# A change to a kernel

A Trainium2 kernel in raw Bass. Each change is traced through the code before it is run; then its result is given, and at the end why.

## The inputs

From the reference program:

~~~python
kernel_name = 'mk_flamingo_gated_d4_seqx_r8_39d388'
~~~

The reference program's inputs, by name, type and shape:

~~~text
x: float32 [32, 64, 128]
ctx_768: float32 [32, 64, 96]
g_xattn: float32 [4]
g_ffn: float32 [4]
L0_xattn_Wq: float32 [128, 128]
L0_xattn_bq: float32 [128]
L0_xattn_Wk: float32 [96, 128]
L0_xattn_bk: float32 [128]
L0_xattn_Wv: float32 [96, 128]
L0_xattn_bv: float32 [128]
L0_ffn_w_gate: float32 [512, 128]
L0_ffn_w_up: float32 [512, 128]
L0_ffn_w_down: float32 [128, 512]
L1_xattn_ln1_g: float32 [128]
L1_xattn_ln1_b: float32 [128]
L1_xattn_ln2_g: float32 [96]
L1_xattn_ln2_b: float32 [96]
L1_xattn_Wq: float32 [128, 128]
L1_xattn_bq: float32 [128]
L1_xattn_Wk: float32 [96, 128]
L1_xattn_bk: float32 [128]
L1_xattn_Wv: float32 [96, 128]
L1_xattn_bv: float32 [128]
L1_xattn_Wo: float32 [128, 128]
L1_xattn_bo: float32 [128]
L1_ffn_gate_w: float32 [16, 128]
L1_ffn_w1: float32 [16, 128, 128]
L1_ffn_w2: float32 [16, 128, 128]
L1_ffn_shared_gu: float32 [256, 128]
L1_ffn_shared_down: float32 [128, 128]
L2_xattn_Wq: float32 [128, 128]
L2_xattn_Wk: float32 [96, 128]
L2_xattn_Wv: float32 [96, 128]
L2_xattn_Wo: float32 [128, 128]
L2_xattn_bo: float32 [128]
L2_ffn_w_gate: float32 [128, 8]
L2_ffn_w1: float32 [8, 128, 256]
L2_ffn_w3: float32 [8, 128, 256]
L2_ffn_w2: float32 [8, 256, 128]
L3_xattn_w_q: float32 [128, 128]
L3_xattn_b_q: float32 [128]
L3_xattn_w_k: float32 [96, 128]
L3_xattn_b_k: float32 [128]
L3_xattn_w_v: float32 [96, 128]
L3_xattn_b_v: float32 [128]
L3_xattn_w_o: float32 [128, 128]
L3_xattn_b_o: float32 [128]
L3_ffn_Wg: float32 [8, 128]
L3_ffn_W1: float32 [8, 352, 128]
L3_ffn_W2: float32 [8, 352, 128]
L3_ffn_W3: float32 [8, 128, 352]
~~~

## The kernel

This version passes the check below. Parts that the changes do not touch are left out, as marked.

~~~python
from contextlib import ExitStack
import numpy as np
import concourse.bass as bass
from concourse import mybir
F32 = mybir.dt.float32
BF16 = mybir.dt.bfloat16
F32R = mybir.dt.float32r
U32 = mybir.dt.uint32
I32 = mybir.dt.int32
ALU = mybir.AluOpType
ACT = mybir.ActivationFunctionType
AX = mybir.AxisListType
P = 128
SEQS, LEN, DIM = 32, 64, 128
CTX = 96
TILES = SEQS * LEN // P
GROUPS = TILES // 4
EPS = 1e-5
HEADS, HEAD = 16, 8
INNER = 512
ROUND = 1.5 * 2.0 ** 23
FAR = -1.0e30
HIGH_BITS = 0xFFFFF000
ATT_DEPTH = 8
QFF_DEPTH = 6
C_IDENT, C_HEAD, C_VALUE, C_SEQ, C_IOTA, C_END = 0, 128, 132, 260, 388, 404
def constants():
    c = np.zeros((P, C_END), np.float32)
    row = np.arange(P)
    c[:, C_IDENT:C_HEAD] = np.eye(P)
    c[:, C_HEAD:C_VALUE] = (row[:, None] // HEAD) % 4 == np.arange(4)[None, :]
    c[:, C_VALUE:C_SEQ] = (row[:, None] // LEN) == (row[None, :] // HEAD) % 2
    c[:, C_SEQ:C_IOTA] = np.where(row[:, None] // LEN == row[None, :] // LEN, 0.0, FAR)
    c[:, C_IOTA:C_END] = np.arange(16)[None, :]
    return c
class Tile:
    def __init__(self, pair, r, least_pair):
        self.t = pair * 2 + r
        self.par = r % 2
        self.half = pair + r // 2
        self.least = least_pair * 2 + r
def tile_steps(eng, body, depth):
    def steps(pair, least, ends):
        for r in range(2):
            def at(d, r=r):
                tile = Tile(pair, r - d, least)
                if ends and not 0 <= tile.t < TILES:
                    return None
                return tile
            body(at)
    first = (depth + 3) // 2
    for pair in range(first):
        steps(pair, pair, True)
    with eng.Fori(first, TILES // 2) as pair:
        steps(pair, first, False)
    for pair in range(TILES // 2, (TILES + depth + 1) // 2):
        steps(pair, pair, True)
def build(nc, a, out, stop_after=8):
    with ExitStack() as ctx:
        def sb(name, shape, dt=F32):
            return ctx.enter_context(nc.sbuf_tensor(name, shape, dt))
        def sem(name):
            return ctx.enter_context(nc.semaphore(name))
# ... lines 64 to 66 left out
        head_mask = const[:, C_HEAD:C_VALUE]
        value_mask = const[:, C_VALUE:C_SEQ]
        seq_mask = const[:, C_SEQ:C_IOTA]
        iota = const[:, C_IOTA:C_END]
        ident16 = sb("ident16", [P, P], BF16)
        ones = sb("ones", [P, P])
        gates = sb("gates", [P, 8])
        att_w = sb("att_w", [P, 4, 4, P])
        att_col = sb("att_col", [P, 4, 2])
# ... lines 76 to 89 left out
        xnn = sb("xnn", [P, 2, P])
        inT = sb("inT", [P, 2, 2, P])
        ctx2 = sb("ctx2", [P, 2, 2, 2, LEN])
        qT = sb("qT", [P, 2, P])
        qz = sb("qz", [P, 2, 4, P])
        kT = sb("kT", [P, 2, P])
        kx = sb("kx", [P, 2, 2, 4, LEN])
        vx = sb("vx", [P, TILES, 2, 8, 18])
        top = sb("top", [P, 2, HEADS])
        prob = sb("prob", [P, 2, HEADS * LEN])
# ... lines 100 to 103 left out
        on = sb("on", [P, 2, P])
        oT = sb("oT", [P, 2, P])
        bias_row = sb("bias_row", [P, P])
        value_col = sb("value_col", [P, 4])
# ... lines 108 to 128 left out
        xT = sb("xT", [P, TILES, P])
        v1 = xT
        gate_nat = sb("gate_nat", [16, 2, P])
        gate_w = sb("gate_w", [P, 3, 16])
# ... lines 133 to 153 left out
        ps = ctx.enter_context(nc.psum_tensor("ps", [P, 8, 512], F32))
# ... lines 155 to 158 left out
        p_qk = ps[:, 6, 0:256]
        p_v = ps[:, 7, 0:256]
        p_y = ps[:, 7, 0:P]
        setup_loaded, later_loaded = sem("setup_loaded"), sem("later_loaded")
        x_loaded, ctx_all_loaded, q_loaded = sem("x_loaded"), sem("ctx_all_loaded"), sem("q_loaded")
# ... lines 164 to 172 left out
        xnn_ready = sem("xnn_ready")
        row_done, row_copied, x_biased = sem("row_done"), sem("row_copied"), sem("x_biased")
        x_stats, ctx_stats, moe_stats = sem("x_stats"), sem("ctx_stats"), sem("moe_stats")
        in_turned, in_copied = sem("in_turned"), sem("in_copied")
        qk_projected, v_projected = sem("qk_projected"), sem("v_projected")
        qk_copied, v_copied = sem("qk_copied"), sem("v_copied")
        scored, top_ready, centered, exped = sem("scored"), sem("top_ready"), sem("centered"), sem("exped")
        p_turned, p_copied_act, p_copied_dve = sem("p_turned"), sem("p_copied_act"), sem("p_copied_dve")
        attended, sum_inverted, normed = sem("attended"), sem("sum_inverted"), sem("normed")
        o_turned, o_copied, y_done = sem("o_turned"), sem("o_copied"), sem("y_done")
        x_done = sem("x_done")
        qw_step, qw_rounded, qw_turned, qw_copied = sem("qw_step"), sem("qw_rounded"), sem("qw_turned"), sem("qw_copied")
        q_gu_ready, hs_top, hs_floor, q_stats = sem("q_gu_ready"), sem("hs_top"), sem("hs_floor"), sem("q_stats")
# ... lines 186 to 205 left out
            def __init__(self, layer, experts, shared, pieces, turned):
                self.layer, self.experts, self.shared = layer, experts, shared
                self.pieces, self.turned = pieces, turned
                self.passes = experts + shared
                self.units = 4 * len(pieces)
        MOES = {1: Moe(1, 16, 1, [(0, 128)], True),
                2: Moe(2, 8, 0, [(0, 128), (128, 128)], False),
                3: Moe(3, 8, 0, [(0, 128), (128, 128), (256, 96)], True)}
        base_units, base_passes, base_turned, base_loads = {}, {}, {}, {}
        u = p_ = tn = 0
        for L, m in MOES.items():
# ... lines 217 to 220 left out
        LOADS = {1: 2, 2: 3, 3: 7}
        def loads_of(L, n):
            return 3 if L == 1 and n == 0 else LOADS[L]
        for par in range(2):
            c = 0
# ... lines 226 to 228 left out
        def loads_until(L, n, half):
            extra = 1 if L == 1 and n.par == 0 else 0
            return (half + 1) * LOADS[L] + base_loads[L, n.par] + extra
        def x_ready(eng, sub, tile=None):
            if sub == 0:
                return
            L = (sub - 1) // 2
            if sub % 2 == 0 and L >= 1:
                eng.wait_ge(moe_used, 4 * (base_passes[L] + MOES[L].passes))
            else:
                base = {1: 0, 2: 16, 3: 32, 5: 48, 7: 64}[sub]
                eng.wait_ge(x_done, base + (TILES if tile is None else tile.t + 1))
        xn_base = {0: 0, 4: 16, 6: 32}
        x_done_base = {0: 0, 1: 16, 2: 32, 4: 48, 6: 64}
        class Att:
            def __init__(self, L):
                self.L, self.sub, self.base = L, 2 * L, 16 * L
                self.multi = L >= 2
                self.mbase = 16 * (L - 2)
                self.obase = 16 * (L - 1)
                self.scale = [1.0, P ** -0.5, HEAD ** -0.5, HEAD ** -0.5][L]
                self.p_oT, self.p_y, self.p_qk = (p_oT, p_y, p_qk) if self.multi else (ps[:, 1, 0:P], ps[:, 2, 0:P], ps[:, 3, 0:256])
        ATT = [Att(L) for L in range(4)]
        def free_again(eng, s, base, tile, lag, per=1):
            if base + per * (tile.least - lag + 1) > 0:
                eng.wait_ge(s, base + per * (tile.t - lag + 1))
        def att_sync(sp, A):
            def body(at):
                if (i := at(0)) is not None:
                    free_again(sp, in_turned, A.base, i, 2)
                    sp.dma_start(ctx_nat[:, i.par, 0:CTX], ctx_d[i.t]).then_inc(ctx_loaded[i.par], 16)
            tile_steps(sp, body, 0)
        def att_pool(pool, A):
            def body(at):
                if (i := at(0)) is not None:
                    free_again(pool, in_turned, A.base, i, 2)
                    pool.tensor_copy(ctx_nat[:, i.par, 0:CTX], ctx_all[:, i.t, :]).then_inc(ctx_placed, 1)
            tile_steps(pool, body, 0)
        def att_vector(dve, A):
            x_ready(dve, A.sub)
            if A.L == 0:
                qff_scales(dve)
                dve.wait_ge(ctx_all_loaded, 16)
            else:
                if A.L == 1:
                    dve.wait_ge(q_stats, TILES)
                else:
                    dve.wait_ge(moe_stats, 4 * (A.L - 1))
                norm_roots(dve, 0)
            dve.wait_ge(row_done, A.L + 1)
            dve.tensor_scalar(bias_row[:, :], ps[:, 7, 0:P], gates[:, A.L:A.L + 1], None, ALU.mult).then_inc(row_copied, 1)
            dve.wait_ge(row_copied, A.L + 1)
            if A.L == 1:
                second = moments[:, 2, :, 1]
                linked_ln(dve, dve.tensor_tensor(second, moments[:, 0, :, 1], rstd[:, 0, :], ALU.mult))
                linked_ln(dve, dve.tensor_tensor(second, second, rstd[:, 0, :], ALU.mult))
                norm_roots(dve, 2)
                linked_ln(dve, dve.tensor_tensor(rstd[:, 2, :], rstd[:, 2, :], rstd[:, 0, :], ALU.mult))
            def body(at):
                if A.multi and (i := at(5)) is not None:
                    dve.wait_ge(p_turned, A.base + i.t + 1)
                    free_again(dve, attended, A.base, i, 2)
                    dve.tensor_copy(probT[:, i.par, 4:8, :], ps[:, 5, :].rearrange("p (m q) -> p m q", q=P)).then_inc(p_copied_dve, 1)
                if A.L >= 1 and (i := at(7)) is not None:
                    dve.wait_ge(y_done, A.obase + i.t + 1)
                    dve.wait_ge(x_biased, A.base + i.t + 1)
                    dve.scalar_tensor_tensor(x[:, i.t, :], A.p_y, gates[:, A.L:A.L + 1], x[:, i.t, :],
                                             ALU.mult, ALU.add).then_inc(x_done, 1)
                if (i := at(0)) is not None:
                    free_again(dve, in_turned, A.base, i, 2)
                    if A.L != 1:
                        norm_tile(dve, A.sub, i)
                    else:
                        r = i.par
                        dve.tensor_scalar(xnn[:, r, :], x[:, i.t, :], moments[:, 0, i.t, 0:1], rstd[:, 2, bass.ds(i.t, 1)],
                                          ALU.subtract, ALU.mult)
                        dve.tensor_scalar(ctx_norm[:, r, 0:CTX], ctx_all[:, i.t, :], moments[:, 1, i.t, 0:1],
                                          rstd[:, 1, bass.ds(i.t, 1)], ALU.subtract, ALU.mult).then_inc(xnn_ready, 1)
                if (i := at(4)) is not None:
                    r = i.par
                    dve.wait_ge(scored, A.base + i.t + 1)
                    free_again(dve, p_turned, A.base, i, 2)
                    if A.multi:
                        sc = p_score.rearrange("p g (n k) -> p g n k", k=LEN)
                        tp = top[:, r, :].rearrange("p (g n) -> p g n", g=4)
                        dve.tensor_reduce(tp, sc, AX.X, ALU.max).then_inc(top_ready, 1)
                        dve.wait_ge(top_ready, A.base + i.t + 1)
                        dve.tensor_tensor(prob[:, r, :].rearrange("p (g n k) -> p g n k", g=4, k=LEN), sc,
                                          tp.unsqueeze(3).broadcast_to([P, 4, 4, LEN]), ALU.subtract).then_inc(centered, 1)
                    else:
                        dve.scalar_tensor_tensor(prob[:, r, 0:P], ps[:, 0, 0:P], A.scale, seq_mask, ALU.mult, ALU.add).then_inc(top_ready, 1)
                        dve.wait_ge(top_ready, A.base + i.t + 1)
                        dve.tensor_reduce(top[:, r, 0:1], prob[:, r, 0:P], AX.X, ALU.max, negate=True).then_inc(centered, 1)
                if (i := at(5)) is not None:
                    r = i.par
                    dve.wait_ge(attended, A.base + i.t + 1)
                    if A.multi:
                        for b in range(2):
                            rows = slice(LEN * b, LEN * b + LEN)
                            last = dve.reciprocal(rinv[rows, r, :].rearrange("p (m j) -> p m j", j=2), p_o[rows, :, b, 16:18])
                        last.then_inc(sum_inverted, 1)
                        free_again(dve, o_turned, A.obase, i, 2)
                        dve.wait_ge(sum_inverted, A.base + i.t + 1)
                        for b in range(2):
                            rows = slice(LEN * b, LEN * b + LEN)
                            last = dve.tensor_tensor(on[rows, r, :].rearrange("p (m j e) -> p m j e", j=2, e=HEAD),
                                                     p_o[rows, :, b, 0:16].rearrange("p m (j e) -> p m j e", j=2),
                                                     rinv[rows, r, :].rearrange("p (m j) -> p m j", j=2).unsqueeze(3)
                                                     .broadcast_to([LEN, 8, 2, HEAD]), ALU.mult)
                        last.then_inc(normed, 1)
                    else:
                        dve.reciprocal(rinv[:, r, 0:1], rsum[:, r, 0:1]).then_inc(sum_inverted, 1)
                        dve.wait_ge(sum_inverted, A.base + i.t + 1)
                        if A.L == 0:
                            dve.tensor_scalar(rgate[:, r:r + 1], rinv[:, r, 0:1], gates[:, 0:1], None, ALU.mult).then_inc(normed, 1)
                            dve.wait_ge(normed, A.base + i.t + 1)
                            dve.wait_ge(x_biased, A.base + i.t + 1)
                            dve.scalar_tensor_tensor(x[:, i.t, :], ps[:, 5, 0:P], rgate[:, r:r + 1], x[:, i.t, :],
                                                     ALU.mult, ALU.add).then_inc(x_done, 1)
                        else:
                            free_again(dve, o_turned, A.obase, i, 2)
                            dve.tensor_scalar(on[:, r, :], ps[:, 5, 0:P], rinv[:, r, 0:1], None, ALU.mult).then_inc(normed, 1)
                if (i := at(2)) is not None:
                    r = i.par
                    dve.wait_ge(v_projected, A.base + i.t + 1)
                    if A.multi:
                        for b in range(2):
                            last = dve.tensor_tensor(vx[:, i.t, b, :, 0:16], p_v[:, P * b:P * b + P].rearrange("p (m c) -> p m c", c=16),
                                                     value_mask.rearrange("p (m c) -> p m c", c=16), ALU.mult)
                        last.then_inc(v_copied, 1)
                    else:
                        dve.tensor_copy(v1[:, i.t, :], p_v[:, 0:P]).then_inc(v_copied, 1)
                if (i := at(2)) is not None:
                    dve.wait_ge(in_turned, A.base + i.t + 1)
                    dve.tensor_tensor(x[:, i.t, :], x[:, i.t, :], bias_row[:, :], ALU.add).then_inc(x_biased, 1)
                if A.L == 0 and (i := at(0)) is not None:
                    dve.bn_stats(stats[:, 1, i.t, :], ctx_all[:, i.t, :]).then_inc(ctx_stats, 1)
                if (i := at(8)) is not None:
                    dve.wait_ge(x_done, x_done_base[A.sub] + i.t + 1)
                    tile_stats(dve, i, A.base)
            tile_steps(dve, body, ATT_DEPTH)
        ln_links = [0]
        def linked_ln(dve, ins):
            ln_links[0] += 1
            ins.then_inc(ln_link, 1)
            dve.wait_ge(ln_link, ln_links[0])
        def tile_stats(dve, i, base):
            dve.bn_stats(stats[:, 0, i.t, :], x[:, i.t, :]).then_inc(x_stats, 1)
        def all_stats(dve, src):
            for t in range(TILES):
                ins = dve.bn_stats(stats[:, 0, t, :], src[:, t, :])
            linked_ln(dve, ins)
        def norm_roots(dve, first, last=None):
            last = first if last is None else last
            def linked(ins):
                linked_ln(dve, ins)
            for n in range(first, min(last, 1) + 1):
                for t in range(TILES):
                    ins = dve.bn_aggr(moments[:, n, t, :], stats[:, n, t, :])
            if first < 2:
                linked(ins)
            some = slice(first, last + 1)
            root, var, half, guess = rstd[:, some, :], nr_a[:, some, :], nr_t[:, some, :], nr_i[:, some, :]
            linked(dve.tensor_scalar(var, moments[:, some, :, 1], EPS, None, ALU.add))
            linked(dve.tensor_scalar(guess, var.bitcast(I32), 1, None, ALU.arith_shift_right))
            linked(dve.tensor_scalar(root.bitcast(I32), guess, -1.0, float(0x5F3759DF), ALU.mult, ALU.add))
            for _ in range(3):
                linked(dve.tensor_tensor(half, var, root, ALU.mult))
                linked(dve.scalar_tensor_tensor(half, half, -0.5, root, ALU.mult, ALU.mult))
                linked(dve.scalar_tensor_tensor(root, half, 1.5, root, ALU.add, ALU.mult))
        def norm_tile(dve, sub, i):
            dve.tensor_scalar(xn[:, i.par, :], x[:, i.t, :], moments[:, 0, i.t, 0:1], rstd[:, 0, bass.ds(i.t, 1)],
                              ALU.subtract, ALU.mult).then_inc(xn_ready, 1)
        def att_scalar(act, A):
            def body(at):
                if (i := at(5)) is not None:
                    act.wait_ge(p_turned, A.base + i.t + 1)
                    free_again(act, attended, A.base, i, 2)
                    if A.multi:
                        act.copy(probT[:, i.par, 0:4, :], ps[:, 4, :].rearrange("p (m q) -> p m q", q=P)).then_inc(p_copied_act, 1)
                    else:
                        act.copy(probT[:, i.par, 0, :], ps[:, 4, 0:P]).then_inc(p_copied_act, 1)
                if (i := at(1)) is not None:
                    r = i.par
                    act.wait_ge(in_turned, A.base + i.t + 1)
                    free_again(act, v_projected, A.base, i, 2)
                    if A.L == 1:
                        act.activation(inT[:, r, 0, :], p_in[:, 0:P], ACT.Identity, bias=ln_col[:, 1:2], scale=ln_col[:, 0:1])
                        act.activation(inT[:, r, 1, :], p_in[:, P:2 * P], ACT.Identity, bias=ln_col[:, 3:4],
                                       scale=ln_col[:, 2:3]).then_inc(in_copied, 1)
                    elif A.multi:
                        act.copy(inT[:, r, 0, :], p_in[:, 0:P])
                        act.copy(ctx2[:, r, :, :, :], p_in[:, P:2 * P].rearrange("p (b k) -> p b k", b=2).unsqueeze(2)
                                 .broadcast_to([P, 2, 2, LEN])).then_inc(in_copied, 1)
                    else:
                        act.copy(inT[:, r, :, :], p_in.rearrange("p (a q) -> p a q", a=2)).then_inc(in_copied, 1)
                if A.L >= 1 and (i := at(6)) is not None:
                    act.wait_ge(o_turned, A.obase + i.t + 1)
                    free_again(act, y_done, A.obase, i, 2)
                    act.copy(oT[:, i.par, :], A.p_oT).then_inc(o_copied, 1)
                if (i := at(4)) is not None:
                    r = i.par
                    act.wait_ge(centered, A.base + i.t + 1)
                    if A.multi:
                        act.activation(prob[:, r, :], prob[:, r, :], ACT.Exp, scale=A.scale).then_inc(exped, 1)
                    else:
                        free_again(act, sum_inverted, A.base, i, 2)
                        act.activation(prob[:, r, 0:P], prob[:, r, 0:P], ACT.Exp, bias=top[:, r, 0:1],
                                       accum_out=rsum[:, r, 0:1]).then_inc(exped, 1)
                if (i := at(2)) is not None:
                    r = i.par
                    act.wait_ge(qk_projected, A.base + i.t + 1)
                    free_again(act, scored, A.base, i, 2)
                    if not A.multi:
                        act.activation(qT[:, r, :], A.p_qk[:, 0:P], ACT.Identity, bias=att_col[:, A.L, 0:1])
                    if A.multi:
                        for g in range(4):
                            rows = slice(32 * g, 32 * g + 32)
                            act.activation(qz[rows, r, g, :], A.p_qk[rows, 0:P], ACT.Identity, bias=att_col[rows, A.L, 0:1])
                        for n in range(4):
                            last = act.activation(kx[:, r, :, n, :], A.p_qk[:, P:2 * P].rearrange("p (b k) -> p b k", b=2),
                                                  ACT.Identity, bias=key_bias4[:, A.L, n:n + 1], scale=head_mask[:, n:n + 1])
                        last.then_inc(qk_copied, 1)
                    else:
                        act.activation(kT[:, r, :], A.p_qk[:, P:2 * P], ACT.Identity, bias=att_col[:, A.L, 1:2]).then_inc(qk_copied, 1)
            tile_steps(act, body, ATT_DEPTH)
        def att_tensor(pe, A):
            wq, wk_, wv, wo = (att_w[:, A.L, n, :] for n in range(4))
            def body(at):
                if (i := at(5)) is not None:
                    r = i.par
                    pe.wait_ge(exped, A.base + i.t + 1)
                    free_again(pe, p_copied_act, A.base, i, 1)
                    if A.multi:
                        free_again(pe, o_copied, A.obase, i, 2)
                        free_again(pe, normed, A.base, i, 1)
                        for m in range(8):
                            last = pe.transpose(ps[:, 4 + m // 4, P * (m % 4):P * (m % 4) + P], prob[:, r, P * m:P * m + P], ident)
                    else:
                        last = pe.transpose(ps[:, 4, 0:P], prob[:, r, 0:P], ident)
                    last.then_inc(p_turned, 1)
                if A.L >= 1 and (i := at(7)) is not None:
                    pe.wait_ge(o_copied, A.obase + i.t + 1)
                    if A.multi:
                        v = at(3)
                        pe.wait_ge(v_copied, A.base + (v.t + 1 if v is not None else TILES))
                    free_again(pe, x_done, x_done_base[A.sub], i, 1)
                    pe.matmul(A.p_y, oT[:, i.par, :], wo, start=True, stop=True).then_inc(y_done, 1)
                if (i := at(1)) is not None:
                    r = i.par
                    if A.L == 1:
                        pe.wait_ge(xnn_ready, i.t + 1)
                    else:
                        pe.wait_ge(xn_ready, xn_base[A.sub] + i.t + 1)
                        if A.L == 0:
                            pe.wait_ge(ctx_loaded[r], 16 * (i.half + 1))
                        else:
                            pe.wait_ge(ctx_placed, A.mbase + i.t + 1)
                    if A.multi:
                        free_again(pe, qk_copied, A.base, i, 2)
                    free_again(pe, in_copied, A.base, i, 1)
                    pe.transpose(p_in[:, 0:P], (xnn if A.L == 1 else xn)[:, r, :], ident)
                    pe.transpose(p_in[:, P:2 * P], (ctx_norm if A.L == 1 else ctx_nat)[:, r, :], ident).then_inc(in_turned, 1)
                if A.L >= 1 and (i := at(6)) is not None:
                    pe.wait_ge(normed, A.base + i.t + 1)
                    if A.multi:
                        p = at(5)
                        pe.wait_ge(p_copied_act, A.base + (p.t + 1 if p is not None else TILES))
                    free_again(pe, o_copied, A.obase, i, 1)
                    pe.transpose(A.p_oT, on[:, i.par, :], ident).then_inc(o_turned, 1)
                def project(i):
                    r = i.par
                    n = at(1) if A.multi else i
                    pe.wait_ge(in_copied, A.base + (n.t + 1 if n is not None else TILES))
                    free_again(pe, qk_copied, A.base, i, 1)
                    pe.matmul(A.p_qk[:, 0:P], wq, inT[:, r, 0, :], start=True, stop=True)
                    keys = ctx2[:, r, :, 0, :] if A.multi else inT[:, r, 1, :]
                    pe.matmul(A.p_qk[:, P:2 * P], wk_, keys, start=True, stop=True).then_inc(qk_projected, 1)
                if not A.multi and (i := at(2)) is not None:
                    project(i)
                if (i := at(5)) is not None:
                    r = i.par
                    pe.wait_ge(p_copied_act, A.base + i.t + 1)
                    pe.wait_ge(v_copied, A.base + i.t + 1)
                    if A.multi:
                        pe.wait_ge(p_copied_dve, A.mbase + i.t + 1)
                        for m in range(8):
                            last = pe.matmul(p_o[:, m, :, :], probT[:, r, m, :], vx[:, i.t, :, m, :], start=True, stop=True)
                    else:
                        free_again(pe, x_done if A.L == 0 else normed, A.base, i, 1)
                        last = pe.matmul(ps[:, 5, 0:P], probT[:, r, 0, :], v1[:, i.t, :], start=True, stop=True)
                    last.then_inc(attended, 1)
                if A.multi and (i := at(2)) is not None:
                    project(i)
                if (i := at(2)) is not None:
                    r = i.par
                    free_again(pe, v_copied, A.base, i, 1)
                    if A.multi:
                        free_again(pe, x_done, x_done_base[A.sub], i, 5)
                    for b in range(2 if A.multi else 1):
                        keys = ctx2[:, r, b, :, :].rearrange("p j k -> p (j k)") if A.multi else inT[:, r, 1, :]
                        last = pe.matmul(p_v[:, P * b:P * b + P], keys, wv, start=True, stop=True)
                    last.then_inc(v_projected, 1)
                if (i := at(3)) is not None:
                    r = i.par
                    pe.wait_ge(qk_copied, A.base + i.t + 1)
                    free_again(pe, centered if A.multi else top_ready, A.base, i, 1)
                    if A.multi:
                        for b in range(2):
                            for g in range(4):
                                last = pe.matmul(ps[LEN * b:LEN * b + LEN, g, 0:256], qz[:, r, g, LEN * b:LEN * b + LEN],
                                                 kx[:, r, b, :, :].rearrange("p n k -> p (n k)"), start=True, stop=True)
                    else:
                        last = pe.matmul(ps[:, 0, 0:P], qT[:, r, :], kT[:, r, :], start=True, stop=True)
                    last.then_inc(scored, 1)
            x_ready(pe, A.sub)
            if A.L == 0:
                pe.matmul(ps[:, 7, 0:P], ones[0:1, :], att_row[0:1, 0, 0, :], start=True, stop=True).then_inc(row_done, 1)
                qff_sum_tensor(pe)
            else:
                if A.L != 2:
                    pe.matmul(ps[:, 7, 0:P], value_bias[:, A.L, :], wo, start=True, stop=False)
                pe.matmul(ps[:, 7, 0:P], ones[0:1, :], att_row[0:1, A.L, 1, :], start=A.L == 2, stop=True).then_inc(row_done, 1)
            pe.wait_ge(row_copied, A.L + 1)
            tile_steps(pe, body, ATT_DEPTH)
        Q_G, Q_U, Q_T, Q_Y = (0, 1), (2, 3), 4, 6
        p16 = ps[:, 4:6, :].rearrange("p b n -> p (b n)").bitcast(BF16)
        p_xq = p16[:, 0:P]
        p_hq = p16[:, 1024:1024 + 512]
        def qff_scales(dve):
            link = [0]
            def linked(ins):
                link[0] += 1
                ins.then_inc(qw_step, 1)
                dve.wait_ge(qw_step, link[0])
            dve.wait_ge(q_loaded, 48)
            linked(dve.tensor_reduce(q_sum[:, 0:3], q_nat[:, :, :], AX.X, ALU.add, apply_absolute_value=True))
            dve.wait_ge(qw_turned, 1)
            linked(dve.tensor_scalar(q_mean[:, 0:3], ps[:, 3, 0:3], 1.0 / (INNER * DIM), EPS, ALU.mult, ALU.max))
            linked(dve.reciprocal(q_scale[:, 0:3], q_mean[:, 0:3]))
            linked(dve.tensor_scalar(q_mean[:, 6:7], q_mean[:, 2:3], gates[:, 4:5], None, ALU.mult))
        def qff_round_weights(pool):
            link = [0]
            def linked(ins):
                link[0] += 1
                ins.then_inc(qw_rounded, 1)
                pool.wait_ge(qw_rounded, link[0])
            pool.wait_ge(qw_step, 3)
            for n in range(3):
                linked(pool.tensor_scalar(q_tmp[:, n, :], q_nat[:, n, :], q_scale[:, n:n + 1], 1.0, ALU.mult, ALU.min))
                linked(pool.tensor_scalar(q_tmp[:, n, :], q_tmp[:, n, :], -1.0, ROUND, ALU.max, ALU.add))
                linked(pool.tensor_scalar(q_int[:, n, :], q_tmp[:, n, :], -ROUND, None, ALU.add))
        def qff_vector(dve):
            dve.wait_ge(x_stats, TILES)
# ... lines 583 to 587 left out
            linked_ln(dve, ins)
            linked_ln(dve, dve.tensor_reduce(q_top[:, 0, :], xn_all[:, :, :], AX.X, ALU.max, apply_absolute_value=True))
            linked_ln(dve, dve.tensor_scalar(q_top[:, 1, :], q_top[:, 0, :], EPS, 1.0 / 127.0, ALU.max, ALU.mult))
            linked_ln(dve, dve.reciprocal(q_top[:, 2, :], q_top[:, 1, :]))
            for t in range(TILES):
                ins = dve.tensor_scalar(xn_all[:, t, :], xn_all[:, t, :], q_top[:, 2, t:t + 1], ROUND, ALU.mult, ALU.add)
            linked_ln(dve, ins)
            for g in range(4):
                dve.tensor_scalar(xq[:, 4 * g:4 * g + 4, :], xn_all[:, 4 * g:4 * g + 4, :], -ROUND, None, ALU.add).then_inc(xq_ready, 1)
            for k in range(2):
                ins = dve.tensor_scalar(q_gu[:, :, k], q_top[:, 1, :], q_mean[:, k:k + 1], None, ALU.mult)
            ins.then_inc(q_gu_ready, 1)
            dve.wait_ge(q_gu_ready, 1)
            def body(at):
                if (i := at(5)) is not None:
                    dve.wait_ge(q_down, i.t + 1)
                    dve.wait_ge(hs_ready, 2 * i.t + 2)
                    dve.scalar_tensor_tensor(x[:, i.t, :], ps[:, Q_Y + i.par, 0:P], hs_down[:, bass.ds(i.t, 1)], x[:, i.t, :],
                                             ALU.mult, ALU.add).then_inc(x_done, 1)
                if (i := at(3)) is not None:
                    r = i.par
                    dve.wait_ge(hq_scaled, i.t + 1)
                    free_again(dve, hq_turned, 0, i, 2)
                    dve.tensor_scalar(hq[:, r, :], hq_t[:, r, :], -ROUND, None, ALU.add).then_inc(hq_ready, 1)
                if (i := at(1)) is not None:
                    r = i.par
# ... lines 614 to 617 left out
                if (i := at(1)) is not None:
                    r = i.par
                    dve.wait_ge(hid_ready, i.t + 1)
                    dve.tensor_reduce(hs_col[:, r, 0:1], hid[:, r, :], AX.X, ALU.max, apply_absolute_value=True).then_inc(hs_top, 1)
                if (i := at(6)) is not None:
                    dve.wait_ge(x_done, 16 + i.t + 1)
                    dve.bn_stats(stats[:, 0, i.t, :], x[:, i.t, :]).then_inc(q_stats, 1)
                if (i := at(1)) is not None:
# ... lines 626 to 634 left out
        def qff_turn_weights(act):
            for n in range(3):
                act.wait_ge(qw_turned, n + 2)
                act.copy(qw[:, n, :], p16[:, 1024 * (n % 2):1024 * (n % 2) + 512]).then_inc(qw_copied, 1)
# ... lines 639 to 660 left out
        def qff_sum_tensor(pe):
            pe.wait_ge(qw_step, 1)
            pe.matmul(ps[:, 3, 0:4], ones[:, :], q_sum[:, 0:4], start=True, stop=True).then_inc(qw_turned, 1)
        def qff_prepare_tensor(pe):
            for n in range(3):
                pe.wait_ge(qw_rounded, 3 * n + 3)
                if n == 2:
                    pe.wait_ge(qw_copied, 1)
                for c in range(4):
                    src = q_int[:, n, P * c:P * c + P]
                    last = pe.transpose(p16[:, 1024 * (n % 2) + P * c:1024 * (n % 2) + P * c + P], src, ident16[:, :])
                last.then_inc(qw_turned, 1)
        def qff_tensor(pe):
# ... lines 674 to 683 left out
            def body(at):
                if (i := at(0)) is not None:
                    r = i.par
                    free_again(pe, hid_ready, 0, i, 2)
                    pe.matmul(ps[:, Q_G[r], :], xqT[:, i.t, :], qw[:, 0, :], start=True, stop=True)
                    pe.matmul(ps[:, Q_U[r], :], xqT[:, i.t, :], qw[:, 1, :], start=True, stop=True).then_inc(gu_ready, 1)
                if (i := at(4)) is not None:
                    r = i.par
                    pe.wait_ge(hq_copied, i.t + 1)
                    free_again(pe, x_done, 16, i, 2)
                    for c in range(4):
                        last = pe.matmul(ps[:, Q_Y + r, 0:P], hqT[:, r, c, :], qw[:, 2, P * c:P * c + P], start=(c == 0), stop=(c == 3))
# ... lines 696 to 703 left out
        BANK_T, BANK_G, BANK_U, BANK_Y = 0, (2, 3), (4, 5), (6, 7)
        class Pass:
            def __init__(self, n, par, half, least):
                self.n, self.par, self.half, self.least = n, par, half, least
            def next(self):
                return Pass(self.n + 1, 1 - self.par, self.half + self.par, self.least + 1)
        def expert_passes(eng, M, body):
            def fixed(n):
                body(Pass(n, n % 2, n // 2, n), n + 1 < M.passes)
            fixed(0)
            fixed(1)
            ends = (M.passes - 1) // 2
            with eng.Fori(1, ends) as pair:
                for r in range(2):
                    body(Pass(pair * 2 + r, r, pair, 2 + r), True)
            for n in range(2 * ends, M.passes):
                fixed(n)
        def weights_sync(sp, M, n, more=True):
            L, r = M.layer, n.par
            if L == 2:
# ... lines 724 to 727 left out
                return
            if L == 3 and n.least >= 2:
                wait_free(sp, w_turned2, 0, 1, n)
            else:
                wait_free(sp, w_turned, base_turned[L], 1, n)
            if L == 1:
                if isinstance(n.n, int) and n.n == 0:
                    gu = a["L1_ffn_shared_gu"]
                    sp.dma_start(w_nat[:, r, 0, 0:P], gu[0:P, :]).then_inc(w_loaded[r], 16)
# ... lines 737 to 746 left out
        def wait_free(eng, s, base, per, n, lag=2):
            if base + per * (n.least - lag + 1) > 0:
                eng.wait_ge(s, base + per * (n.n - lag + 1))
        def moe_sync(sp, M):
            L = M.layer
            if L == 1:
                sp.wait_ge(x_done, 32)
            if L == 2:
                sp.wait_ge(moe_y, 4 * base_passes[2])
                sp.wait_ge(w_copied, base_turned[2])
            if L == 3:
                sp.wait_ge(moe_y, 4 * base_passes[3])
            expert_passes(sp, M, lambda n, more: weights_sync(sp, M, n))
        def turn_weights(pe, M, n):
# ... lines 761 to 764 left out
            wait_free(pe, w_copied, base_turned[L], 1, n, 1)
            shared = L == 1 and isinstance(n.n, int) and n.n == 0
            if L == 3:
                for k in range(2):
# ... lines 769 to 779 left out
        def moe_tensor(pe, M):
            L, nc_ = M.layer, len(M.pieces)
            ub, yb, sub = base_units[L], 4 * base_passes[L], 2 * L + 1
            x_ready(pe, sub)
            if L != 2:
                k = 0 if L == 1 else 1
# ... lines 786 to 794 left out
            for g in range(4):
                pe.wait_ge(x_copied, 4 * (L - 1) + g + 1)
                for t in range(4 * g, 4 * g + 4):
                    last = pe.matmul(ps[:, BANK_Y[1], 16 * t:16 * t + 16], xT[:, t, :], gate_w[:, L - 1, :], start=True, stop=True)
            last.then_inc(logits_done, 1)
            turn_weights(pe, M, Pass(0, 0, 0, 0))
# ... lines 801 to 803 left out
            def body(n, more):
# ... lines 805 to 810 left out
                pe.wait_ge(w_low, base_passes[L] + n.n + 1)
                up = L != 1 or (isinstance(n.n, int) and n.n == 0)
                def down(g):
                    pe.wait_ge(units_h, ub + M.units * n.n + nc_ * (g + 1))
                    if g == 1 and isinstance(n.n, int) and n.n == 0:
                        pe.wait_ge(logits_copied, L)
                    wait_free_group(pe, moe_used, yb, n, g, 2)
                    for j in range(4):
                        for c, (off, size) in enumerate(M.pieces):
                            last = pe.matmul(ps[:, BANK_Y[g % 2], P * j:P * j + P], h[0:size, g % 2, c, P * j:P * j + P],
                                             w_dn[0:size, r, c, :], start=(c == 0), stop=(c == nc_ - 1))
                    last.then_inc(moe_y, 1)
                for g in range(4):
                    for c, (off, size) in enumerate(M.pieces):
# ... lines 825 to 830 left out
                        for kind, bank in enumerate((BANK_G, BANK_U)[:2 if up else 1]):
                            p_unit = ps[0:size, bank[s], :]
                            pe.matmul(p_unit, w_hi[:, r, kind, off:off + size], high, start=True, stop=False)
                            pe.matmul(p_unit, w_hi[:, r, kind, off:off + size], low, start=False, stop=False)
                            last = pe.matmul(p_unit, w_lo[:, r, kind, off:off + size], high, start=False, stop=True)
                        last.then_inc(units_up, 1)
                    if more and g == 1:
                        turn_weights(pe, M, n.next())
                    if g:
                        down(g - 1)
                    if more and g == 1:
                        turn_rest(pe, M, n.next())
                down(3)
            expert_passes(pe, M, body)
        def wait_free_group(eng, s, base, n, g, lag):
            if base + 4 * n.least + g - lag + 1 > 0:
                eng.wait_ge(s, base + 4 * n.n + g - lag + 1)
        def moe_scalar(act, M):
# ... lines 849 to 871 left out
            def body(n, more):
                r = n.par
                up = L != 1 or (isinstance(n.n, int) and n.n == 0)
                for g in range(4):
                    for c, (off, size) in enumerate(M.pieces):
# ... lines 877 to 882 left out
                        else:
                            wait_free_group(act, moe_y, yb, n, g, 2)
                            act.activation(h[0:size, g % 2, c, :], ps[0:size, BANK_G[k % 2], :], ACT.Silu).then_inc(units_h, 1)
                    if more and g == 1:
                        copy_weights(act, M, n.next())
                        copy_rest(act, M, n.next())
# ... lines 889 to 908 left out
        def copy_rest(act, M, n):
            if M.layer == 3:
                act.wait_ge(w_turned2, n.n + 1)
                act.copy(w_dn[0:96, n.par, 2, :], ps[0:96, BANK_T, 0:P]).then_inc(w_copied, 1)
        w_part, w_turned2 = sem("w_part"), sem("w_turned2")
        def turn_rest(pe, M, n):
            if M.layer == 3:
                pe.wait_ge(w_part, n.n + 1)
                pe.transpose(ps[0:96, BANK_T, 0:P], w_nat[:, n.par, 2, 256:352], ident).then_inc(w_turned2, 1)
# ... lines 918 to 933 left out
        def split_scalar(act, M, n):
            L, r = M.layer, n.par
            wide = [0, 128, 256, 352][L]
            kinds = slice(0, 1 if L == 1 and not (isinstance(n.n, int) and n.n == 0) else 2)
            act.wait_ge(w_masked, base_passes[L] + n.n + 1)
            wait_free(act, moe_y, 4 * base_passes[L], 4, n)
            act.copy(w_hi[:, r, kinds, 0:wide], w_mask[:, kinds, 0:wide]).then_inc(w_high, 1)
        def moe_vector(dve, M):
            L, nc_ = M.layer, len(M.pieces)
            ub, yb, sub = base_units[L], 4 * base_passes[L], 2 * L + 1
            K, E = {1: 4, 2: 2, 3: 2}[L], M.experts
# ... lines 945 to 960 left out
            def linked(ins):
                link[0] += 1
                ins.then_inc(route_link, 1)
                dve.wait_ge(route_link, link[0])
# ... lines 965 to 1016 left out
            def body(n, more):
                up = L != 1 or (isinstance(n.n, int) and n.n == 0)
                def add(g):
                    dve.wait_ge(moe_y, yb + 4 * n.n + g + 1)
                    wait_free(dve, moe_used, yb + g, 4, n, 1) if n.least else None
# ... lines 1022 to 1050 left out
        NAMES = {0: ("L0_xattn_Wq", "L0_xattn_Wk", "L0_xattn_Wv", None),
# ... lines 1052 to 1054 left out
        COLS = [(0, 0, "L0_xattn_bq"), (0, 1, "L0_xattn_bk"), (1, 0, "L1_xattn_bq"), (1, 1, "L1_xattn_bk"),
                (3, 0, "L3_xattn_b_q"), (3, 1, "L3_xattn_b_k")]
        ROWS = [(0, 0, "L0_xattn_bv"), (1, 0, "L1_xattn_bv"), (1, 1, "L1_xattn_bo"), (2, 1, "L2_xattn_bo"),
                (3, 0, "L3_xattn_b_v"), (3, 1, "L3_xattn_b_o")]
        SETUP = 16 * (3 + 3 + 3)
        LATER = 16 * (12 + 4 + 5 + 4 + 3 + 3)
        def column(name):
            return a[name].rearrange("(p n) -> p n", n=1)
        def row(name):
            return a[name].rearrange("(n p) -> n p", n=1)
# ... lines 1065 to 1067 left out
            def load(to, src):
                n[0] += 16
                sp.dma_start(to, src).then_inc(signal[0], 16)
            def weights(L):
                for k, name in enumerate(NAMES[L]):
                    if name:
                        rows = P if k in (0, 3) else CTX
                        load(att_w[0:rows, L, k, :], a[name])
                for l, k, name in COLS:
                    if l == L:
                        load(att_col[:, L, k:k + 1], column(name))
                for l, k, name in ROWS:
                    if l == L:
                        load(att_row[0:1, L, k, :], row(name))
# ... lines 1082 to 1107 left out
        def setup_pool(pool):
# ... lines 1109 to 1118 left out
            pool.memset(qz[:, :, :, :], 0.0)
            pool.memset(vx[:, :, :, :, :], 0.0).then_inc(setup_pad, 1)
        def setup_norms(dve):
            dve.wait_ge(x_loaded, 16)
            all_stats(dve, x)
            norm_roots(dve, 0)
        def setup_vector(dve):
            dve.wait_ge(setup_loaded, SETUP)
            dve.wait_ge(setup_pad, 1)
            dve.tensor_copy(ident16[:, :], ident).then_inc(setup_done, 1)
            dve.tensor_copy(vx[:, :, :, :, 16:18].rearrange("p t b m j -> p (t b) m j"),
                            value_mask.rearrange("p (m j e) -> p m j e", j=2, e=HEAD)[:, :, :, 0].unsqueeze(1)
                            .broadcast_to([P, 2 * TILES, 8, 2]))
        def later_pool(pool):
            pool.wait_ge(later_loaded, LATER)
            for L in range(2, 4):
                pool.tensor_scalar(key_bias4[:, L, :], head_mask, att_col[:, L, 1:2], None, ALU.mult)
            for L in (1, 3):
                ins = pool.tensor_scalar(value_bias[:, L, :], ones[:, :], value_col[:, L:L + 1], None, ALU.mult)
            ins.then_inc(later_done, 1)
# ... lines 1139 to 1157 left out
        def _(pool):
            setup_pool(pool)
            qff_round_weights(pool)
            later_pool(pool)
            for L in (2, 3):
                if 2 * L < stop_after:
                    att_pool(pool, ATT[L])
        @block.scalar
        def _(act):
            act.wait_ge(setup_loaded, SETUP)
            act.activation(gates[:, :], gates[:, :], ACT.Tanh).then_inc(gates_done, 1)
            for L in range(4):
                if L == 1:
# ... lines 1171 to 1195 left out
        def _(dve):
            setup_norms(dve)
            setup_vector(dve)
            dve.wait_ge(gates_done, 1)
            for L in range(4):
                if 2 * L < stop_after:
                    att_vector(dve, ATT[L])
                if 2 * L + 1 < stop_after:
                    qff_vector(dve) if L == 0 else moe_vector(dve, MOES[L])
_INS = ["x", "ctx_768", "g_xattn", "g_ffn",
# ... lines 1206 to 1216 left out
STOP = 8
def kernel(**inputs):
# ... lines 1219 to 1224 left out
    for name in _INS + ["const"]:
        a = constants() if name == "const" else _np.ascontiguousarray(inputs[name])
        arrays[f"in_{name}_dram"] = a
        aps[name] = nc.dram_tensor(f"in_{name}_dram", a.shape, _mybir.dt.from_np(a.dtype), kind="ExternalInput").ap()
    out = nc.dram_tensor("out_0_dram", (SEQS, LEN, DIM), F32, kind="ExternalOutput").ap()
# ... lines 1230 to 1233 left out
~~~

## The check

Each version is built for the chip and then run in the instruction-level simulator with its race detector on. The run must end, and the outputs must be finite and agree with the reference within bounds. A version can fail by a data race, a semaphore race, a deadlock, NaN or inf, wrong values, a read of memory that it has not written, or a refusal by the build. The simulator fills memory that was never written with NaN and refuses most reads of bytes that still belong to an earlier tile. The race detector takes semaphore waits and drains, with what follows from them, as order. Queue order serves between TensorE's matmuls and transposes, except in the row-tile case below; on another engine it does not order a compute instruction's write after an earlier compute instruction's read, whatever the distance. It also counts as data races, when nothing orders them, two engines on one PSUM bank and 32-partition quadrant, reads included; two matmuls from different row tiles of one tiling mode into one bank and quadrant; and two Pool instructions in which different Q7 cores both read or both write the same 16 partitions, the cores being counted from each operand's start partition. A wait on an engine's compute instruction covers its earlier compute instructions. Most reads of SBUF or PSUM bytes last written under another tensor's name are refused, padding included.

## Change 1, to the kernel above

~~~diff
--- before.py
+++ after.py
@@ -289,11 +289,16 @@
                     dve.wait_ge(p_turned, A.base + i.t + 1)
                     free_again(dve, attended, A.base, i, 2)
                     dve.tensor_copy(probT[:, i.par, 4:8, :], ps[:, 5, :].rearrange("p (m q) -> p m q", q=P)).then_inc(p_copied_dve, 1)
-                if A.L >= 1 and (i := at(7)) is not None:
-                    dve.wait_ge(y_done, A.obase + i.t + 1)
-                    dve.wait_ge(x_biased, A.base + i.t + 1)
-                    dve.scalar_tensor_tensor(x[:, i.t, :], A.p_y, gates[:, A.L:A.L + 1], x[:, i.t, :],
-                                             ALU.mult, ALU.add).then_inc(x_done, 1)
+                if (i := at(2)) is not None:
+                    r = i.par
+                    dve.wait_ge(v_projected, A.base + i.t + 1)
+                    if A.multi:
+                        for b in range(2):
+                            last = dve.tensor_tensor(vx[:, i.t, b, :, 0:16], p_v[:, P * b:P * b + P].rearrange("p (m c) -> p m c", c=16),
+                                                     value_mask.rearrange("p (m c) -> p m c", c=16), ALU.mult)
+                        last.then_inc(v_copied, 1)
+                    else:
+                        dve.tensor_copy(v1[:, i.t, :], p_v[:, 0:P]).then_inc(v_copied, 1)
                 if (i := at(0)) is not None:
                     free_again(dve, in_turned, A.base, i, 2)
                     if A.L != 1:
@@ -348,16 +353,11 @@
                         else:
                             free_again(dve, o_turned, A.obase, i, 2)
                             dve.tensor_scalar(on[:, r, :], ps[:, 5, 0:P], rinv[:, r, 0:1], None, ALU.mult).then_inc(normed, 1)
-                if (i := at(2)) is not None:
-                    r = i.par
-                    dve.wait_ge(v_projected, A.base + i.t + 1)
-                    if A.multi:
-                        for b in range(2):
-                            last = dve.tensor_tensor(vx[:, i.t, b, :, 0:16], p_v[:, P * b:P * b + P].rearrange("p (m c) -> p m c", c=16),
-                                                     value_mask.rearrange("p (m c) -> p m c", c=16), ALU.mult)
-                        last.then_inc(v_copied, 1)
-                    else:
-                        dve.tensor_copy(v1[:, i.t, :], p_v[:, 0:P]).then_inc(v_copied, 1)
+                if A.L >= 1 and (i := at(7)) is not None:
+                    dve.wait_ge(y_done, A.obase + i.t + 1)
+                    dve.wait_ge(x_biased, A.base + i.t + 1)
+                    dve.scalar_tensor_tensor(x[:, i.t, :], A.p_y, gates[:, A.L:A.L + 1], x[:, i.t, :],
+                                             ALU.mult, ALU.add).then_inc(x_done, 1)
                 if (i := at(2)) is not None:
                     dve.wait_ge(in_turned, A.base + i.t + 1)
                     dve.tensor_tensor(x[:, i.t, :], x[:, i.t, :], bias_row[:, :], ALU.add).then_inc(x_biased, 1)
@@ -467,13 +467,15 @@
                     else:
                         last = pe.transpose(ps[:, 4, 0:P], prob[:, r, 0:P], ident)
                     last.then_inc(p_turned, 1)
-                if A.L >= 1 and (i := at(7)) is not None:
-                    pe.wait_ge(o_copied, A.obase + i.t + 1)
+                if (i := at(2)) is not None:
+                    r = i.par
+                    free_again(pe, v_copied, A.base, i, 1)
                     if A.multi:
-                        v = at(3)
-                        pe.wait_ge(v_copied, A.base + (v.t + 1 if v is not None else TILES))
-                    free_again(pe, x_done, x_done_base[A.sub], i, 1)
-                    pe.matmul(A.p_y, oT[:, i.par, :], wo, start=True, stop=True).then_inc(y_done, 1)
+                        free_again(pe, x_done, x_done_base[A.sub], i, 6)
+                    for b in range(2 if A.multi else 1):
+                        keys = ctx2[:, r, b, :, :].rearrange("p j k -> p (j k)") if A.multi else inT[:, r, 1, :]
+                        last = pe.matmul(p_v[:, P * b:P * b + P], keys, wv, start=True, stop=True)
+                    last.then_inc(v_projected, 1)
                 if (i := at(1)) is not None:
                     r = i.par
                     if A.L == 1:
@@ -520,15 +522,13 @@
                     last.then_inc(attended, 1)
                 if A.multi and (i := at(2)) is not None:
                     project(i)
-                if (i := at(2)) is not None:
-                    r = i.par
-                    free_again(pe, v_copied, A.base, i, 1)
+                if A.L >= 1 and (i := at(7)) is not None:
+                    pe.wait_ge(o_copied, A.obase + i.t + 1)
                     if A.multi:
-                        free_again(pe, x_done, x_done_base[A.sub], i, 5)
-                    for b in range(2 if A.multi else 1):
-                        keys = ctx2[:, r, b, :, :].rearrange("p j k -> p (j k)") if A.multi else inT[:, r, 1, :]
-                        last = pe.matmul(p_v[:, P * b:P * b + P], keys, wv, start=True, stop=True)
-                    last.then_inc(v_projected, 1)
+                        v = at(2)
+                        pe.wait_ge(v_copied, A.base + (v.t + 1 if v is not None else TILES))
+                    free_again(pe, x_done, x_done_base[A.sub], i, 1)
+                    pe.matmul(A.p_y, oT[:, i.par, :], wo, start=True, stop=True).then_inc(y_done, 1)
                 if (i := at(3)) is not None:
                     r = i.par
                     pe.wait_ge(qk_copied, A.base + i.t + 1)
~~~

### Trace

1. The diff, hunk by hunk.
   - DVE, first hunk: at(7), the x update from `A.p_y`, leaves this place. The at(2) copy of `p_v` into `vx`/`v1` (`v_projected`, `v_copied`) takes it, before at(0).
   - DVE, second hunk: the x update goes where the v copy stood, after at(5) and before the x bias add.
   - PE, third hunk: the y matmul (`o_copied`, `v_copied`, `x_done`, `y_done`) leaves. The v matmuls into `p_v` (bank 7) move up, before the at(1) transposes; the `x_done` lag goes from 5 to 6.
   - PE, fourth hunk: the y matmul goes after `project`, and its `v_copied` wait uses at(2) instead of at(3).

2. Bank 7 in the multi layers (2 and 3), where `p_y` and `p_v` share it. At step s the v matmul handles tile s-2, and the latest y before it is tile s-8, from step s-1. `free_again(pe, x_done, x_done_base[A.sub], i, 6)` waits for base+s-7, which is tile s-8's x update. At s=10 that is base+3, tile 2. The y matmul of step s then waits for `v_copied` at base+s-1, tile s-2, the v just made. At steps 18 to 22 at(2) is None and the wait is for TILES. The alternation holds, and lag 6 matches the new order.

3. Can the new order form a cycle? At step s DVE's v copy needs only the v matmul of step s. That matmul needs `v_copied` for tile s-3 and `x_done` for tile s-8, both from DVE step s-1. The y matmul needs `o_copied` for tile s-7 (ACT step s-1) and DVE's v copy, which now precedes DVE's wait on `y_done`. DVE's at(5) waits on `attended`, which PE issues before y. The waits point backwards throughout; no cycle.

4. DVE's x update against other work on x: at(7) handles tile s-7, the bias add s-2, statistics s-8. The update keeps its `x_biased` wait, and the statistics wait on `x_done`. Different tiles in one step, so this closes.

5. What ordered the v matmul's read of `inT` or `ctx2`? The moved block has no `in_copied` wait of its own. In the old order `project(i)` ran first with `pe.wait_ge(in_copied, A.base + (n.t + 1 if n is not None else TILES))`.
   For the multi layers n = at(1), so `project` at step s-1 waited for tile s-2. The v matmul of step s reads `ctx2` of tile s-2, so it remains covered. At step 2, step 1 has no `project`, as at(2) is None there; this first multi trip is uncovered as well.

6. The non-multi layers, A.L=0, base 0. `project` waits only for its own tile i, and it now follows the v matmul.
   - Step 1: PE transposes tile 0 into `p_in` and increments `in_turned` to 1. ACT waits for that and runs `act.copy(inT[:, r, :, :], ...)`, raising `in_copied` to 1.
   - Step 2: at(5) is None, so no `exped` wait. The v matmul of tile 0 comes first. `free_again(pe, v_copied, A.base, i, 1)` tests 0+0 > 0 and emits nothing; the `x_done` wait is for multi only. The matmul then reads `inT[:, 0, 1, :]`.
   The first `in_copied` wait for tile 0 is in the at(1) block of step 2 (`free_again(pe, in_copied, A.base, i, 1)`, value 1), after that read.

7. Does some earlier PE wait cover ACT's copy indirectly? PE's earlier waits are `row_copied`, `qw_step`, `xn_ready` and `ctx_loaded`, none of which follows ACT's copy of tile 0. That copy itself waits for PE's transposes of tile 0, immediately before. ACT and TensorE have independent streams joined only by semaphores, as the Trainium skill's architecture page states, so nothing orders this write and this read.

8. A middle trip: at step 10 PE first waits for `exped` at 6, which ACT raises in step 9 after its at(1) copy of tile 8. That covers v tile 8. So from step 5 on the order holds indirectly. At step 3, `v_copied` at 1 says nothing of ACT's tile 1 copy; at step 4, the prior `qk_copied` wait covers only tile 1, whereas v reads tile 2. Steps 2, 3 and 4 stay open. The last v, tile 15 at step 17, has an `exped` wait in front.

9. Weighing: the bank 7 exchange and the waits close. The lost order on `inT` is met at the third step of layer 0: PE reads `inT` while ACT's copy is unordered with it. Those bytes may also hold NaN, but the unordered pair is there on every schedule. A data race on `inT` between ACT and PE is the forecast.

Verdict before the run: it fails with a data race (chance of passing: 3 in 100).

### Result

The version failed with a data race.

~~~text
RaceCondition: Single-core race (core 0)
WRITE(inT) without proper synchronization with prior op READ(inT) which is PE instruction #5, but this WRITE is only synchronized with PE instructions through #4.
Prior Instruction I-2368 :  PE Matmult out=[dt.float32@ps_set+3584:[[4096, 128], [1, 128]]] in=[dt.float32@att_w_set+256:[[2048, 128], [1, 128]], dt.float32@inT_set+128:[[512, 128], [1, 128]]] start_tensor_calc=True stop_tensor_calc=True tile_size=(128, 128) tile_position=(0, 0)  update:S[v_projected]++1
Current Instruction I-423 : ACT TensorCopy wait:S[in_turned]>=1 out=[dt.float32@inT_set:[[512, 128], [1, 256]]] in=[dt.float32@ps_set+3072:[[4096, 128], [1, 256]]]  update:S[in_copied]++1
~~~

## Trying a fix

Step 6 found this fault: PE #5 is the moved v matmul of tile 0 reading `inT_set+128`, while `in_turned>=1` orders ACT's write only behind transpose #4. The v block needs its own `in_copied` wait, which also covers step 8's trips and step 5's first multi trip.

~~~diff
--- before.py
+++ after.py
@@ -470,4 +470,5 @@
                 if (i := at(2)) is not None:
                     r = i.par
+                    pe.wait_ge(in_copied, A.base + i.t + 1)
                     free_again(pe, v_copied, A.base, i, 1)
                     if A.multi:
~~~

The wait puts each v matmul after ACT's copy of its tile, in every layer. That copy needs only transposes of the step before, so no cycle forms. Project's reads now follow `v_projected`, yet ACT's next write into the same half waits on a later `in_turned`, which covers them. Bank 7 alternates with lag 6. The residual risk is a second hidden fault in the left-out lines. Chance of passing: 91 in 100.

The patched version passed the check.

The pass confirms the wait as a cure for the printed check; the patched version was not run on a chip. The forecast's "That copy needs only transposes of the step before" is false: the copy also has `free_again(act, v_projected, A.base, i, 2)`, met by a still earlier v matmul, so no cycle follows. Nothing of the change is taken back. Calling `project` before the v block would supply the wait only in layers 0 and 1. In the multi layers `project` waits for `in_copied` of the tile of at(1), whose transposes would then stand behind that wait on PE's queue, so it would deadlock.

## Why change 1 failed

The rule, from the message and the Trainium skill's big-picture page, is that engines run in parallel and synchronise only through semaphores. Before the change the at(1) block and `project(i)` both stood in front of the v matmul, and in layer 0 the `in_copied` wait of either protected the v matmul's read of tile 0 too. A chip would be harmed, since the matmul could read `inT` before ACT has filled it.

The trace in hindsight. Steps 6 and 7 decided it, and both hold. Recounted: lag 6 gives base+3 at step 10, `exped` 6 at step 10 covers tile 8, and steps 2, 3 and 4 are open in layer 0.

The failing run stopped before the first trip of the multi layers, open in step 5; the patched version closes it with the same wait at base+1. The patched version keeps the bank 7 order of steps 2 and 3, so its pass settles those doubts for the simulator. Step 7's list of PE's earlier waits covers the printed lines only, because the start of the tensor block is left out. Any wait there comes before tile 0's transposes, so it cannot follow ACT's copy, and the conclusion stands.

To carry over. When a block moves ahead of another on the same engine's queue, list the waits that the overtaken block made on its behalf, and check the first trips, where indirect waits such as `exped` are not yet issued.
